# PSUM bank assignment and ordering in the feed-forward quantisation tail: a second transposed copy of tile 0, tile 2's bank and the warm-up matmuls

A Trainium2 kernel in raw Bass, reviewed for correctness before it was run.

## The reference

~~~python
import numpy as np
import jax
import jax.numpy as jnp
def _softmax(x, axis=-1):
    return jax.nn.softmax(x, axis=axis)
def _gelu(x):
    return jax.nn.gelu(x, approximate=True)
def _silu(x):
    return jax.nn.silu(x)
def _sigmoid(x):
    return jax.nn.sigmoid(x)
def _layernorm(x, axis=-1, eps=1e-05):
    m = jnp.mean(x, axis=axis, keepdims=True)
    v = jnp.var(x, axis=axis, keepdims=True)
    return (x - m) / jnp.sqrt(v + eps)
def _scatter_add(tgt, idx, src, axis=0):
    return tgt.at[idx].add(src)
def _segment_sum(src, seg, n):
    return jax.ops.segment_sum(src, seg, n)
kernel_name = 'mk_audio_tower_d1_tok_audfeat2048_r4_dbf379'
def setup_inputs(seed: int=0):
    np.random.seed(seed)
    _w = jnp.asarray
    def _rec_inputs():
        import jax
        import jax.numpy as jnp
        _rk = jax.random.key(seed)
        x = -0.000392918 + 0.999932 * jax.random.normal(jax.random.fold_in(_rk, 1), (64, 125, 64), jnp.float32)
        return x
    x = _rec_inputs()
    def _L0_tok_setup():
        import jax, jax.numpy as jnp
        import numpy as np
        TIN = 16
        FEAT = 64
        IN_DIM = TIN * FEAT
        HDIM = 512
        EPS = 1e-06
        def layer_norm(x, gamma, beta, eps):
            mu = jnp.mean(x, axis=-1, keepdims=True)
            var = jnp.mean(jnp.square(x - mu), axis=-1, keepdims=True)
            return (x - mu) * jax.lax.rsqrt(var + eps) * gamma + beta
        key = jax.random.key(seed)
        ks = jax.random.split(key, 4)
        x = jax.random.normal(ks[0], (64, 1024, FEAT), dtype=jnp.float32)
        W = jax.random.normal(ks[1], (IN_DIM, HDIM), dtype=jnp.float32) / np.sqrt(IN_DIM)
        b = jnp.zeros((HDIM,), dtype=jnp.float32)
        g1 = jnp.ones((IN_DIM,), dtype=jnp.float32)
        b1 = jnp.zeros((IN_DIM,), dtype=jnp.float32)
        g2 = jnp.ones((HDIM,), dtype=jnp.float32)
        b2 = jnp.zeros((HDIM,), dtype=jnp.float32)
        return {'x': x, 'W': W, 'b': b, 'g1': g1, 'b1': b1, 'g2': g2, 'b2': b2}
    _L0_tok_all = _L0_tok_setup()
    _L0_tok_in = {k: v for k, v in _L0_tok_all.items() if k in ('W', 'b', 'g1', 'b1', 'g2', 'b2')}
    del _L0_tok_all
    def _L0_attn_setup():
        import jax, jax.numpy as jnp
        import numpy as np
        import math
        D_MODEL = 512
        N_HEADS = 16
        D_HEAD = 128
        BATCH = 2
        SEQ = 512
        key = jax.random.key(seed)
        ks = jax.random.split(key, 5)
        std = 0.02
        x = jax.random.normal(ks[0], (BATCH, SEQ, D_MODEL), dtype=jnp.float32)
        W_Q = std * jax.random.normal(ks[1], (N_HEADS, D_HEAD, D_MODEL), dtype=jnp.float32)
        W_K = std * jax.random.normal(ks[2], (N_HEADS, D_HEAD, D_MODEL), dtype=jnp.float32)
        W_V = std * jax.random.normal(ks[3], (N_HEADS, D_HEAD, D_MODEL), dtype=jnp.float32)
        W_O = std * jax.random.normal(ks[4], (N_HEADS, D_MODEL, D_HEAD), dtype=jnp.float32)
        return {'x': x, 'W_Q': W_Q, 'W_K': W_K, 'W_V': W_V, 'W_O': W_O}
    _L0_attn_all = _L0_attn_setup()
    _L0_attn_in = {k: v for k, v in _L0_attn_all.items() if k in ('W_Q', 'W_K', 'W_V', 'W_O')}
    del _L0_attn_all
    def _L0_ffn_setup():
        import jax, jax.numpy as jnp
        import numpy as np
        FP8_MAX = 448.0
        SCALE_EPS = 1e-07
        key = jax.random.key(seed)
        k1, k2, k3 = jax.random.split(key, 3)
        in_f, out_f = (512, 512)
        x = jax.random.normal(k1, (4, 1024, in_f), dtype=jnp.float32)
        w_fp32 = jax.random.normal(k2, (out_f, in_f), dtype=jnp.float32) * (1.0 / np.sqrt(in_f))
        weight = w_fp32.astype(jnp.float8_e4m3fn).astype(jnp.float32)
        weight_scale = jnp.ones((), dtype=jnp.float32)
        bound = 1.0 / np.sqrt(in_f)
        bias = jax.random.uniform(k3, (out_f,), dtype=jnp.float32, minval=-bound, maxval=bound)
        return {'x': x, 'weight': weight, 'weight_scale': weight_scale, 'bias': bias}
    _L0_ffn_all = _L0_ffn_setup()
    _L0_ffn_in = {k: v for k, v in _L0_ffn_all.items() if k in ('weight', 'weight_scale', 'bias')}
    del _L0_ffn_all
    return {'x': x, 'L0_tok_W': _L0_tok_in['W'], 'L0_tok_b': _L0_tok_in['b'], 'L0_tok_g1': _L0_tok_in['g1'], 'L0_tok_b1': _L0_tok_in['b1'], 'L0_tok_g2': _L0_tok_in['g2'], 'L0_tok_b2': _L0_tok_in['b2'], 'L0_attn_W_Q': _L0_attn_in['W_Q'], 'L0_attn_W_K': _L0_attn_in['W_K'], 'L0_attn_W_V': _L0_attn_in['W_V'], 'L0_attn_W_O': _L0_attn_in['W_O'], 'L0_ffn_weight': _L0_ffn_in['weight'], 'L0_ffn_weight_scale': _L0_ffn_in['weight_scale'], 'L0_ffn_bias': _L0_ffn_in['bias']}
def reference(x, L0_tok_W, L0_tok_b, L0_tok_g1, L0_tok_b1, L0_tok_g2, L0_tok_b2, L0_attn_W_Q, L0_attn_W_K, L0_attn_W_V, L0_attn_W_O, L0_ffn_weight, L0_ffn_weight_scale, L0_ffn_bias):
    import jax
    import jax.numpy as jnp
    def _L0_tok_ref(x, W, b, g1, b1, g2, b2):
        import jax, jax.numpy as jnp
        import numpy as np
        TIN = 16
        FEAT = 64
        IN_DIM = TIN * FEAT
        HDIM = 512
        EPS = 1e-06
        def layer_norm(x, gamma, beta, eps):
            mu = jnp.mean(x, axis=-1, keepdims=True)
            var = jnp.mean(jnp.square(x - mu), axis=-1, keepdims=True)
            return (x - mu) * jax.lax.rsqrt(var + eps) * gamma + beta
        bsz, T, F = x.shape
        n_patch = T // TIN
        x = x[:, :n_patch * TIN, :].reshape(bsz, n_patch, TIN * F)
        x = layer_norm(x, g1, b1, EPS)
        x = jnp.einsum('bpd,dh->bph', x, W) + b
        return layer_norm(x, g2, b2, EPS)
    def _L0_attn_ref(x, W_Q, W_K, W_V, W_O):
        import jax, jax.numpy as jnp
        import numpy as np
        import math
        D_MODEL = 512
        N_HEADS = 16
        D_HEAD = 128
        BATCH = 2
        SEQ = 512
        d_head = W_Q.shape[1]
        seq_len = x.shape[1]
        scale = 1.0 / math.sqrt(d_head)
        q = jnp.einsum('bsd,hed->bhse', x, W_Q)
        k = jnp.einsum('bsd,hed->bhse', x, W_K)
        v = jnp.einsum('bsd,hed->bhse', x, W_V)
        scores = jnp.einsum('bhse,bhme->bhsm', q, k) * scale
        causal = jnp.triu(jnp.ones((seq_len, seq_len), dtype=bool), k=1)
        scores = jnp.where(causal, jnp.float32(-1000000000.0), scores)
        pattern = jax.nn.softmax(scores, axis=-1)
        z = jnp.einsum('bhsm,bhme->bhse', pattern, v)
        out = jnp.einsum('bhse,hde->bsd', z, W_O)
        return out
    def _L0_ffn_ref(x, weight, weight_scale, bias):
        import jax, jax.numpy as jnp
        import numpy as np
        FP8_MAX = 448.0
        SCALE_EPS = 1e-07
        scale = jnp.maximum(jnp.max(jnp.abs(x)) / FP8_MAX, SCALE_EPS)
        x_q = (x / scale).astype(jnp.float8_e4m3fn).astype(jnp.float32)
        w = weight * weight_scale
        out = jnp.einsum('bsi,oi->bso', x_q, w) + bias
        return out
    h = _L0_tok_ref(x, L0_tok_W, L0_tok_b, L0_tok_g1, L0_tok_b1, L0_tok_g2, L0_tok_b2)
    h = h + _L0_attn_ref(_layernorm(h, axis=-1), L0_attn_W_Q, L0_attn_W_K, L0_attn_W_V, L0_attn_W_O)
    h = h + _L0_ffn_ref(_layernorm(h, axis=-1), L0_ffn_weight, L0_ffn_weight_scale, L0_ffn_bias)
    return h
_drawn_inputs = setup_inputs
def setup_inputs(seed=0):
    import zlib
    import numpy as np
    out = dict(_drawn_inputs(seed))
    spreads = {'L0_tok_b': (0.0, 0.1),
     'L0_tok_g1': (1.0, 0.2),
     'L0_tok_b1': (0.0, 0.1),
     'L0_tok_g2': (1.0, 0.2),
     'L0_tok_b2': (0.0, 0.1)}
    factors = {'L0_ffn_bias': 64.0}
    for name, (base, spread) in spreads.items():
        noise = np.random.default_rng([zlib.crc32(name.encode()), seed]).standard_normal(out[name].shape)
        drawn = base * np.exp(spread * noise) if base else spread * noise
        out[name] = jnp.asarray(drawn.astype(out[name].dtype))
    for name, factor in factors.items():
        out[name] = (out[name] * factor).astype(out[name].dtype)
    return out
~~~

## The kernel before

This version failed with a data race:

~~~text
PsumBankConflict: PSUM bank conflict (core 0): PE WRITE(bank1) and the earlier DVE READ(bank1) both use PSUM bank 1, partitions 0-31, and nothing orders them: the earlier instruction is DVE instruction #299 and engine PE is only synchronized with DVE instructions through #298. Two engines may not access one 2048-byte PSUM bank within the same 32-partition quadrant at the same time, reads included and whether or not their bytes overlap (here partitions 0-127 on DVE and 0-111 on PE): the bank is one single-ported RAM per partition and the hardware does not arbitrate. On trn2 the NEFF runs to completion and NRT reports TRAINIUM_NC_ERROR_TYPE_PSUM_COLLISION (NRT_EXEC_COMPLETED_WITH_ERR, code 1004), a colliding read can return corrupted data and a colliding Activation or DVE write is mostly dropped; measured for every pairing of a PE write, an Activation read or write and a DVE read or write in one block, clean across quadrants and across banks. Order the two with a semaphore wait, or put them on different banks. (neuron-cc's scheduler fences such pairs, in a pass concourse does not run; Tile serializes the accesses to each PSUM bank.)
Prior Instruction I-1995 : DVE TensorReduce wait:S[max_ps]>=1 out=[dt.float32@q_scale_set:[[2, 128], [1, 1]]] in=[dt.float32@bank1_set:[[512, 128], [1, 112]]] op=AluOpType.max axis=AxisListType.X  update:S[dve_step]++1
[cut]
~~~

Parts that the change does not touch are left out, as marked.

~~~python
import math
from contextlib import ExitStack
import concourse.bass as bass
from concourse import mybir
ALU = mybir.AluOpType
ACT = mybir.ActivationFunctionType
AX = mybir.AxisListType
F32 = mybir.dt.float32
F32R = mybir.dt.float32r
BF16 = mybir.dt.bfloat16
BATCH, PATCHES = 64, 7
ROWS = BATCH * PATCHES
IN_DIM = 1024
D = 512
WARM_START, WARM_STATS, WARM_RSTD, WARM_SCALE = 9, 2, 3, 3
HEADS, E = 16, 128
PAIRS = HEADS // 2
TILES = 4
KD_ALL, KD_HALF = D // 128, D // 256
TR = ROWS // TILES
KIN = IN_DIM // 128
PIECES = ((0, 0, KD_HALF), (0, KD_HALF, KD_ALL)) + tuple((t, 0, KD_ALL) for t in range(1, TILES))
RESULTS = tuple((t, slice(0, D)) for t in range(TILES - 1)) + ((TILES - 1, slice(0, D // 2)),
                                                               (TILES - 1, slice(D // 2, D)))
B_LO = 32
TOKW_PIECES = ((0, 2), (2, 4), (4, 6), (6, 8))
KD = D // 128
QKV = 3 * KD * E
WCOLS = QKV + D
SCALE = 1.0 / math.sqrt(E)
LN_EPS, NORM_EPS = 1e-6, 1e-5
ROOTS = {0: LN_EPS, 1: LN_EPS, 2: LN_EPS, 3: LN_EPS, TILES: LN_EPS, 2 * TILES: NORM_EPS, TILES + 1: LN_EPS,
         2 * TILES + 1: NORM_EPS, TILES + 2: LN_EPS, 2 * TILES + 2: NORM_EPS, TILES + 3: LN_EPS,
         2 * TILES + 3: NORM_EPS}
NORM_ROOT = list(ROOTS).index(2 * TILES)
FP8_MAX, SCALE_EPS = 448.0, 1e-7
SHIFT_20 = 2.0 ** 20
QUANTUM_MIN = 1.5 * 2.0 ** (20 - 6)
def audio_tower(nc, patches, tok_w, heads_w, ffn_w, tok_g1, tok_b1, tok_b, tok_g2, tok_b2,
                ffn_scale, ffn_bias, mask, ident, out):
    with ExitStack() as ctx:
        def sb(name, shape, dt=F32):
            return ctx.enter_context(nc.sbuf_tensor(name, shape, dt))
        def sem(name):
            return ctx.enter_context(nc.semaphore(name))
        ident_sb = sb("ident_sb", [128, 128])
        mask_sb = sb("mask_sb", [TR, TILES * TR])
        g1_col = sb("g1_col", [128, KIN])
# ... lines 49 to 58 left out
        h_sb = sb("h_sb", [TR, TILES, D])
        hn_sb = sb("hn_sb", [TR, TILES, D])
        ht_hi = sb("ht_hi", [128, KD, ROWS], F32R)
        ht_lo = sb("ht_lo", [128, KD, ROWS], F32R)
# ... lines 63 to 72 left out
        v_nat = [[x_in[:, 2 * g + s, D:2 * D].rearrange("p (t e) -> p t e", t=TILES) for s in range(2)]
                 for g in range(2)]
        prob = [sb("prob", [TR, ROWS])[:], hn_sb[:, 0, 0:ROWS]]
        prob_t = [sb("prob_t", [TR, ROWS])[:], hn_sb[:, 1, 0:ROWS]]
        z_hi = [sb(f"z_hi{s}", [128, TILES, TR], F32R) for s in range(2)]
        z_lo = [sb(f"z_lo{s}", [128, TILES, TR], F32R) for s in range(2)]
# ... lines 79 to 86 left out
        centred_sb = x_in[:, :, 0:D]
        normed_t = xt[:].rearrange("p a (b r) -> p (a b) r", b=2)
        rounded_t = sb("rounded_t", [128, TILES, KD * TR])
        quantum_t = sb("quantum_t", [128, TILES, KD * TR], BF16)
        NCOL = 4 * TILES
        LAST = 3 * TILES
# ... lines 93 to 107 left out
        q_factor_20 = sb("q_factor_20", [128, 1])
        q_factor = sb("q_factor", [128, 1])
        bank = [ctx.enter_context(nc.psum_tensor(f"bank{i}", [128, 512], F32)) for i in range(4)]
        acc = [ctx.enter_context(nc.psum_tensor(f"acc{t}", [128, D], F32)) for t in range(TILES)]
# ... lines 112 to 144 left out
        qkvw_lo_ok = sem("qkvw_lo_ok")
        outw_hi_ok = sem("outw_hi_ok")
        outw_lo_ok = sem("outw_lo_ok")
        q_ps, k_ps, v_ps = sem("q_ps"), sem("k_ps"), sem("v_ps")
        q_ok, k_ok, vt_ok = sem("q_ok"), sem("k_ok"), sem("vt_ok")
        s_ps = sem("s_ps")
        s_read = sem("s_read")
        shifted = sem("shifted")
        exp_ok = sem("exp_ok")
        prob_ok = sem("prob_ok")
        pt_ps, pt_ok = sem("pt_ps"), sem("pt_ok")
        vn_ps, vn_ok = sem("vn_ps"), sem("vn_ok")
        z_ps, z_hi_ok, z_lo_ok = sem("z_ps"), sem("z_hi_ok"), sem("z_lo_ok")
        o_ps = sem("o_ps")
        turned_ok = sem("turned_ok")
        softmax_step = sem("softmax_step")
        ffnw_scaled = sem("ffnw_scaled")
        ffnw_hi_ok = sem("ffnw_hi_ok")
        ffnw_lo_ok = sem("ffnw_lo_ok")
        ones_ok = sem("ones_ok")
        mean_ok = sem("mean_ok")
        first_mean_ok = sem("first_mean_ok")
        first_variance_ok = sem("first_variance_ok")
        magnitude_ok = sem("magnitude_ok")
        centred = sem("centred")
        last_root_ok = sem("last_root_ok")
        ffn_b_cleared = sem("ffn_b_cleared")
        ffn_b_hi_ok = sem("ffn_b_hi_ok")
        ffn_b_lo_ok = sem("ffn_b_lo_ok")
        last_rstd_ok = sem("last_rstd_ok")
        normed_ok = sem("normed_ok")
        normed_ps = sem("normed_ps")
        y_rest_ok = sem("y_rest_ok")
        normed_t_ok = sem("normed_t_ok")
        row_max_ok = sem("row_max_ok")
        max_ps = sem("max_ps")
        factor_20_ok = sem("factor_20_ok")
        factor_ok = sem("factor_ok")
        quantum_ok = sem("quantum_ok")
        scaled_ok = sem("scaled_ok")
        xq_ok = sem("xq_ok")
        y_ps = sem("y_ps")
        y_ok = sem("y_ok")
        ht_bank = (bank[0], bank[1], bank[3], bank[3])
        block = ctx.enter_context(nc.Block())
        def all_rows(z):
            return z[:].rearrange("p t r -> p (t r)")
        normed_bank = (bank[2], bank[3], bank[0], bank[3])
        def turned_rows(t, c):
            return normed_bank[t][:, c] if t == 0 else normed_t[:, t, c]
        def flat_ffnw(w):
            return w[:].rearrange("p k n -> p (k n)")
        def loop_pairs(eng, step):
            with eng.Fori(0, (PAIRS - 2) // 2) as i:
                step(i * 4 + 2, i * 2 + 1, 1)
                step(i * 4 + 4, i * 2 + 2, 0)
        def by_tile(rows):
            return rows.rearrange("p (t r) -> p t r", t=TILES)
        @block.sync
        def _(sp):
            def load(dst, src, landed):
                sp.dma_start(dst, src).then_inc(landed, 16)
            def load_tokw(i):
                a, b = TOKW_PIECES[i]
                load(tokw_raw[:, a:b, :], tok_w[:, a:b, :], tokw_landed[i])
            for c, landed in ((slice(0, 512), x_landed[0]), (slice(512, IN_DIM), x0_rest_landed)):
                load(x_in[:, 0, c], patches[0][:, c], landed)
            sp.wait_ge(bias_cleared, 2)
            load(tok_b_rows[0:1, :], tok_b[0:1, :], tok_b_landed)
            load(ident_sb[:], ident, ident_landed)
            load(g1_col[:], tok_g1, cols_landed)
            load(b1_col[:], tok_b1, cols_landed)
            load_tokw(0)
            load(x_in[:, 1, :], patches[1], x_landed[1])
            load_tokw(1)
            load_tokw(2)
            load_tokw(3)
            load(x_in[:, 2, :], patches[2], x_landed[2])
            load(x_in[:, 3, :], patches[3], x_landed[3])
            load(g2_row[:], tok_g2.to_broadcast([TR, D]), rows_landed)
            load(b2_row[:], tok_b2.to_broadcast([TR, D]), rows_landed)
            load(mask_sb[:], mask, late_landed)
            load(ffn_scale_col[:], ffn_scale.to_broadcast([128, 1]), late_landed)
# ... lines 228 to 260 left out
            sp.wait_ge(out_stored, 16 * len(RESULTS))
        @block.tensor
        def _(pe):
            def split_product(ps, hi, lo, whi, wlo, first, last):
                nc.tensor.matmul(ps, hi, whi, start=first, stop=False, skip_group_check=True)
                nc.tensor.matmul(ps, hi, wlo, start=False, stop=False, skip_group_check=True)
                return nc.tensor.matmul(ps, lo, whi, start=False, stop=last, skip_group_check=True)
            def keep_warm(n, ps):
                for _ in range(n):
                    nc.tensor.matmul(ps[0:TR, 0:TR], ones_sb[:], ones_sb[:], start=True, stop=True,
                                     skip_group_check=True)
            def patch_transposes(t):
                if t == 0:
                    pe.wait_ge(ident_landed, 16)
                    pe.wait_ge(x0_half_normed, 1)
                else:
                    pe.wait_ge(x_normed, t + 1)
                if t >= 2:
                    pe.wait_ge(xt_ok, KIN * (t - 1))
                for k in range(KIN):
                    if t == 0 and k == KIN // 2:
                        pe.wait_ge(x_normed, 1)
                    b = 2 * (t % 2) + k // 4
                    mm = nc.tensor.transpose(bank[b][:, k % 4 * TR:(k % 4 + 1) * TR],
                                             x_in[:, t, k * 128:(k + 1) * 128], ident_sb[0:TR, 0:TR])
                    if k % 4 == 3:
                        mm.then_inc(xt_ps, 1)
            def begin_with_bias(t):
                nc.tensor.matmul(acc[t][0:TR, :], first_ones[:], tok_b_rows[:], start=True, stop=False,
                                 skip_group_check=True)
            def embed(t, ahead_of):
                for k in range(KIN):
# ... lines 293 to 297 left out
                    pe.wait_ge(xt_ok, KIN * t + k + 1)
                    last = nc.tensor.matmul(acc[t][0:TR, :], xt[:, t % 2, k * TR:(k + 1) * TR], tokw_raw[:, k, :],
                                            start=False, stop=(k == KIN - 1), skip_group_check=True)
                last.then_inc(tok_ps, 1)
            def stream_transposes(t):
                if t == TILES - 1:
                    pe.wait_ge(ht_kept, 1)
                    pe.wait_ge(hn_first_ok, 1)
                else:
                    pe.wait_ge(hn_ok, t + 1)
                if t <= 1:
# ... lines 309 to 311 left out
                for k in range(KD):
                    if t == TILES - 1 and k == KD // 2:
                        pe.wait_ge(hn_ok, t + 1)
                    last = nc.tensor.transpose(ht_bank[t][:, k * TR:(k + 1) * TR],
                                               hn_sb[:, t, k * 128:(k + 1) * 128], ident_sb[0:TR, 0:TR])
                last.then_inc(ht_ps, 1)
            def residual_transpose(c, t):
                pe.wait_ge(h_ok, max(c, t) + 1)
                nc.tensor.matmul(acc[c][:, t * TR:(t + 1) * TR], h_sb[:, t, c * 128:(c + 1) * 128],
                                 ident_sb[0:TR, 0:TR], start=(t == 0), stop=False, is_transpose=True,
                                 skip_group_check=True)
            def residual_turn(t, c):
                return nc.tensor.matmul(acc[t][0:TR, c * 128:(c + 1) * 128], turned[:, c, t * TR:(t + 1) * TR],
                                        ident_sb[:], start=(c == 0), stop=False, is_transpose=True,
                                        skip_group_check=True)
            pe.wait_ge(ones_ok, 1)
            keep_warm(WARM_START, acc[TILES - 1])
            pe.wait_ge(bias_ones_ok, 1)
            pe.wait_ge(tok_b_landed, 16)
# ... lines 331 to 343 left out
            def project(which, ps, s, done=None, rows=slice(0, ROWS), chunks=range(KD)):
                for k in chunks:
                    wh, wl = qkvw_hi[s][:, which, k, :], qkvw_lo[s][:, which, k, :]
                    last = split_product(ps[:, rows], wh, wl, ht_hi[:, k, rows], ht_lo[:, k, rows],
                                         k == 0, k == KD - 1)
                if done is not None:
                    last.then_inc(done, 1)
            def weights_ready(h):
                pe.wait_ge(qkvw_hi_ok, h + 1)
                pe.wait_ge(qkvw_lo_ok, h + 1)
            def prob_transposes(h, s, b):
                pe.wait_ge(prob_ok, h + 1)
                for t in range(TILES):
                    c = slice(t * TR, (t + 1) * TR)
                    last = nc.tensor.transpose(bank[b][0:TR, c], prob[s][:, c], ident_sb[0:TR, 0:TR])
                last.then_inc(pt_ps, 1)
            def weigh_values(h, g, s, b):
                pe.wait_ge(pt_ok, h + 1)
                pe.wait_ge(vn_ok, h + 1)
                for t in range(TILES):
                    c = slice(t * TR, (t + 1) * TR)
                    last = nc.tensor.matmul(bank[b][:, c], v_nat[g][s][:, t, :], prob_t[s][:, c],
                                            start=True, stop=True)
                last.then_inc(z_ps, 1)
            def scores(h, s, b):
                pe.wait_ge(q_ok, h + 1)
                pe.wait_ge(k_ok, h + 1)
                for t in range(TILES):
                    c = slice(t * TR, (t + 1) * TR)
                    last = nc.tensor.matmul(bank[b][0:TR, c], q_t[s][:, c], k_t[s][:, c], start=True, stop=True)
                last.then_inc(s_ps, 1)
            def value_transposes(h, s, b):
                pe.wait_ge(vt_ok, h + 1)
                for t in range(TILES):
                    last = nc.tensor.transpose(bank[b][0:TR, t * E:(t + 1) * E],
                                               v_t[s][:, t * TR:(t + 1) * TR], ident_sb[:])
                last.then_inc(vn_ps, 1)
            def project_out(h, s):
                pe.wait_ge(outw_hi_ok, h + 1)
# ... lines 383 to 389 left out
                for c in range(KD):
                    last = nc.tensor.matmul(acc[c][:, 0:ROWS], outw_hi[s][:, c * 128:(c + 1) * 128],
                                            all_rows(z_lo[s]), start=False, stop=False, skip_group_check=True)
                last.then_inc(o_ps, 1)
            def pair_step(a, p, g):
                weights_ready(a)
# ... lines 396 to 440 left out
            def project_last(which, products, first=False, done=None):
                for k in range(KD):
                    wh, wl = qkvw_hi[0][:, which, k, :], qkvw_lo[0][:, which, k, :]
                    hi, lo = ht_hi[:, k, last_part], ht_lo[:, k, last_part]
                    for w, moving in products(wh, wl, hi, lo):
                        last = nc.tensor.matmul(bank[which][:, last_part], w, moving,
                                                start=first and k == 0 and w is wh, stop=done is not None and k == KD - 1,
                                                skip_group_check=True)
                if done is not None:
                    last.then_inc(done, 1)
            def high(wh, wl, hi, lo):
                return (wh, hi), (wl, hi)
            def low(wh, wl, hi, lo):
                return ((wh, lo),)
            pe.wait_ge(ht_hi_ok, TILES)
            project_last(0, high, first=True)
# ... lines 457 to 513 left out
            turn_rows(2)
            turn_rows(3)
            weigh_values(a, g, 0, 0)
            weigh_values(a + 1, g, 1, 1)
            def rows_of_hi(t, s):
                pe.wait_ge(z_hi_ok, HEADS - 1 + s)
                for w in (outw_hi[s], outw_lo[s]):
                    nc.tensor.matmul(acc[t][0:TR, :], z_hi[s][:, t, :], w[:], start=False, stop=False,
                                     skip_group_check=True)
            def rows_of_lo(t, s):
                pe.wait_ge(z_lo_ok, HEADS - 1 + s)
                last = nc.tensor.matmul(acc[t][0:TR, :], z_lo[s][:, t, :], outw_hi[s][:], start=False,
                                        stop=(s == 1), skip_group_check=True)
                if s == 1:
                    last.then_inc(o_ps, 1)
            pe.wait_ge(outw_hi_ok, HEADS)
            pe.wait_ge(outw_lo_ok, HEADS)
            rows_of_hi(0, 0)
            rows_of_hi(1, 0)
            rows_of_lo(0, 0)
            rows_of_lo(1, 0)
            for t in range(TILES):
                for s in range(0 if t >= 2 else 1, 2):
                    rows_of_hi(t, s)
                    rows_of_lo(t, s)
            def normed_transposes(t):
                pe.wait_ge(normed_ok, t + 1)
                if t == 3:
                    pe.wait_ge(normed_t_ok, 1)
                for k in range(KD):
                    last = nc.tensor.transpose(normed_bank[t][:, k * TR:(k + 1) * TR],
                                               hn_sb[:, t, k * 128:(k + 1) * 128], ident_sb[0:TR, 0:TR])
                last.then_inc(normed_ps, 1)
            def add_bias(t):
                pe.wait_ge(centred, t + 1)
                nc.tensor.matmul(acc[t][0:TR, :], ones_r[:], ffn_b_split[:], start=False, stop=False,
                                 skip_group_check=True)
            def feed_forward(p):
                t, a, b = PIECES[p]
                pe.wait_ge(xq_ok, p + 1)
                for k in range(a, b):
                    for w in (ffnw_hi, ffnw_lo):
                        last = nc.tensor.matmul(acc[t][0:TR, :], xq_t[:, t, k * TR:(k + 1) * TR], w[:, k, :],
                                                start=False, stop=(k == KD - 1 and w is ffnw_lo),
                                                skip_group_check=True)
                if b == KD:
                    last.then_inc(y_ps, 1)
            pe.wait_ge(ffn_b_lo_ok, 1)
            add_bias(0)
            add_bias(1)
            keep_warm(WARM_STATS, bank[0])
            add_bias(2)
            add_bias(3)
            keep_warm(WARM_RSTD, bank[0])
            pe.wait_ge(row_max_ok, 1)
            nc.tensor.matmul(bank[1][:, 0:TR], row_max[:].to_broadcast([TR, 128]), ident_sb[0:TR, 0:TR],
                             start=True, stop=True).then_inc(max_ps, 1)
            normed_transposes(0)
            normed_transposes(1)
            normed_transposes(2)
            keep_warm(WARM_SCALE, bank[1][:, 256:512])
            pe.wait_ge(ffnw_hi_ok, 1)
            pe.wait_ge(ffnw_lo_ok, 1)
            feed_forward(0)
            feed_forward(1)
            normed_transposes(3)
            for p in range(2, len(PIECES)):
                feed_forward(p)
        @block.scalar
        def _(act):
            def hi_part(dst, src):
                return nc.scalar.copy(dst, src)
            def take_root(c):
                i = list(ROOTS).index(c)
                act.wait_ge(variance_ok, i + 1)
                act.wait_ge(eps_ok, len(ROOTS))
                nc.scalar.activation(root[:, i:i + 1], moments[:, c, 1:2], ACT.Sqrt, bias=eps_4[:, i:i + 1],
                                     scale=4.0).then_inc(root_ok, 1)
            def normalise(t, c=slice(0, IN_DIM)):
                act.wait_ge(x_scaled, t + 1)
                nc.scalar.activation(x_in[:, t, c], x_in[:, t, c], ACT.Identity, bias=nmr[:, t:t + 1],
                                     scale=rstd[:, t:t + 1]).then_inc(x_normed, 1)
            def patch_evacuate(t, between=None):
                for half in range(2):
                    if half == 1 and between is not None:
                        between()
                    act.wait_ge(xt_ps, 2 * t + half + 1)
                    if t >= 2 and half == 0:
                        act.wait_ge(tok_ps, t - 1)
                    for k in range(half * KIN // 2, (half + 1) * KIN // 2):
                        nc.scalar.activation(xt[:, t % 2, k * TR:(k + 1) * TR],
                                             bank[2 * (t % 2) + half][:, k % 4 * TR:(k % 4 + 1) * TR],
                                             ACT.Identity, bias=b1_col[:, k:k + 1],
                                             scale=g1_col[:, k:k + 1]).then_inc(xt_ok, 1)
            def normalise_stream(t):
                c = 2 * TILES + t
                act.wait_ge(hn_scaled, t + 1)
                act.wait_ge(h_ok, t + 1)
                nc.scalar.activation(hn_sb[:, t, :], h_sb[:, t, :], ACT.Identity, bias=nmr[:, c:c + 1],
                                     scale=rstd[:, c:c + 1]).then_inc(hn_ok, 1)
            def keep_stream(t):
# ... lines 615 to 731 left out
            nc.scalar.activation(root[:, 0:1], eps_4[:, 0:1], ACT.Sqrt)
            def first_mean():
                act.wait_ge(o_ps, HEADS)
                nc.scalar.activation(hn_sb[:, 0, :], acc[0][0:TR, :], ACT.Identity, scale=1.0 / D,
                                     accum_out=moments[:, LAST, 0:1]).then_inc(first_mean_ok, 1)
            def first_variance():
                act.wait_ge(centred, 1)
                nc.scalar.activation(hn_sb[:, 0, :], centred_sb[:, 0, :], ACT.Square, scale=D ** -0.5,
                                     accum_out=moments[:, LAST, 1:2]).then_inc(first_variance_ok, 1)
            def centre(t):
                if t == 0:
                    act.wait_ge(first_mean_ok, 1)
                else:
                    act.wait_ge(mean_ok, t)
                nc.scalar.activation(centred_sb[:, t, :], acc[t][0:TR, :], ACT.Identity,
                                     bias=moments[:, LAST + t, 0:1], scale=-1.0).then_inc(centred, 1)
            def take_last_roots():
                act.wait_ge(first_variance_ok, 1)
                act.wait_ge(mean_ok, TILES - 1)
                nc.scalar.activation(last_root[:], moments[:, LAST:LAST + TILES, 1], ACT.Sqrt,
                                     bias=eps_4[:, NORM_ROOT:NORM_ROOT + 1], scale=4.0).then_inc(last_root_ok, 1)
            def scale_rows(t):
                act.wait_ge(centred, t + 1)
                act.wait_ge(last_rstd_ok, 1)
                nc.scalar.mul(hn_sb[:, t, :], centred_sb[:, t, :],
                              rstd[:, LAST + t:LAST + t + 1]).then_inc(normed_ok, 1)
            def normed_evacuate(t):
                act.wait_ge(normed_ps, t + 1)
                nc.scalar.copy(normed_t[:, t, :], normed_bank[t][:, 0:KD * TR]).then_inc(normed_t_ok, 1)
            def take_quantum(p):
                t, a, b = PIECES[p]
                c = slice(a * TR, b * TR)
                if t == 0:
                    act.wait_ge(normed_ps, 1)
                else:
                    act.wait_ge(normed_t_ok, t)
                nc.scalar.activation(quantum_t[:, t, c], turned_rows(t, c), ACT.Abs,
                                     scale=q_factor_20[:]).then_inc(quantum_ok, 1)
            def scale_piece(p):
                t, a, b = PIECES[p]
                c = slice(a * TR, b * TR)
                nc.scalar.mul(rounded_t[:, t, c], normed_t[:, t, c], q_factor[:]).then_inc(scaled_ok, 1)
            first_mean()
            centre(0)
            centre(1)
            first_variance()
            centre(2)
            take_last_roots()
            centre(3)
            scale_rows(0)
            scale_rows(1)
            scale_rows(2)
            act.wait_ge(factor_20_ok, 1)
            take_quantum(0)
            take_quantum(1)
            normed_evacuate(1)
            take_quantum(2)
            act.wait_ge(factor_ok, 1)
            scale_piece(2)
            scale_rows(3)
            normed_evacuate(2)
            take_quantum(3)
            normed_evacuate(3)
            take_quantum(4)
            scale_piece(4)
            t, c = RESULTS[-1]
            act.wait_ge(y_ps, t + 1)
            nc.scalar.copy(h_sb[:, t, c], acc[t][0:TR, c]).then_inc(y_rest_ok, 1)
            act.wait_ge(y_rest_ok, 1)
            nc.scalar.dma_start(out[t][:, c], h_sb[:, t, c]).then_inc(out_stored, 16)
        @block.vector
        def _(dve):
            steps = [0]
            def mark(ins):
                steps[0] += 1
                ins.then_inc(dve_step, 1)
                return steps[0]
            def need(step):
                dve.wait_ge(dve_step, step)
            def link(ins):
                need(mark(ins))
            def lo_part(dst, src, hi):
                return nc.vector.tensor_tensor(dst, src, hi.bitcast(F32), ALU.subtract)
            def moments_of(c, parts, rest_landed=None):
                for i, p in enumerate(parts):
                    if i == 1 and rest_landed is not None:
                        dve.wait_ge(rest_landed, 16)
                    last = nc.vector.bn_stats(stats[:, c, i, :], p)
                link(last)
                nc.vector.bn_aggr(moments[:, c, :], stats[:, c, 0:len(parts), :]).then_inc(variance_ok, 1)
            def need_moments(c):
                dve.wait_ge(variance_ok, list(ROOTS).index(c) + 1)
            def rsqrt_from_roots(columns, between=None):
# ... lines 825 to 842 left out
                for c in columns:
                    y, n = rstd[:, c:c + 1], newton[:, c:c + 1]
                    need(done[c])
                    done[c] = mark(nc.vector.scalar_tensor_tensor(out=y, in0=n, scalar=3.0, in1=y,
                                                                  op0=ALU.add, op1=ALU.mult))
                return max(done.values())
            def negative_mean_scaled(c):
                return nc.vector.scalar_tensor_tensor(out=nmr[:, c:c + 1], in0=moments[:, c, 0:1],
                                                      scalar=-1.0, in1=rstd[:, c:c + 1],
                                                      op0=ALU.mult, op1=ALU.mult)
            def patch_moments(t):
                dve.wait_ge(x_landed[t], 16)
                moments_of(t, [x_in[:, t, i * 512:(i + 1) * 512] for i in range(IN_DIM // 512)],
                           x0_rest_landed if t == 0 else None)
            def stream_lo(t):
                dve.wait_ge(ht_hi_ok, t + 1)
                c = slice(t * TR, (t + 1) * TR)
                turned_rows = ht_bank[t][:, 0:KD * TR]
                if t == TILES - 2:
                    dve.wait_ge(ht_kept, 1)
                    turned_rows = v_t[0]
                lo_part(ht_lo[:, :, c], turned_rows.rearrange("p (k r) -> p k r", k=KD),
                        ht_hi[:, :, c]).then_inc(ht_lo_ok, 1)
            def stream_norms(t, own, between=None, patch=None):
                columns = []
                if t is not None:
# ... lines 869 to 872 left out
                    centred_step = mark(nc.vector.scalar_tensor_tensor(
                        out=hn_sb[:, t, :], in0=acc[t][0:TR, :], scalar=moments[:, c, 0:1], in1=g2_row[:],
                        op0=ALU.subtract, op1=ALU.mult))
                    columns.append(c)
# ... lines 877 to 885 left out
                elif own is not None:
                    p = 2 * TILES + own
                    for half, done in enumerate((hn_first_ok, hn_ok)):
                        d = slice(half * D // 2, (half + 1) * D // 2)
                        nc.vector.tensor_scalar(hn_sb[:, own, d], h_sb[:, own, d], moments[:, p, 0:1],
                                                rstd[:, p:p + 1], ALU.subtract, ALU.mult).then_inc(done, 1)
                if t is not None:
                    need(centred_step)
                    nc.vector.scalar_tensor_tensor(out=h_sb[:, t, :], in0=hn_sb[:, t, :],
                                                   scalar=rstd[:, c:c + 1], in1=b2_row[:],
                                                   op0=ALU.mult, op1=ALU.add).then_inc(h_ok, 1)
# ... lines 897 to 927 left out
            stream_norms(1, 0)
            stream_norms(None, 1, between=lambda i: split_qkv(0, 0) if i == 0 else None)
            stream_norms(2, None, between=lambda i: stream_lo(0) if i == 0 else None)
            stream_norms(None, 2, between=lambda i: stream_lo(1) if i == 0 else None)
            stream_norms(3, None)
            stream_norms(None, 3)
            stream_lo(2)
            stream_lo(3)
            def over_keys(col):
                return col[:, :, None].to_broadcast([TR, TILES, TR])
            def softmax_mask(h, s, b):
                dve.wait_ge(s_ps, h + 1)
# ... lines 940 to 1017 left out
            def magnitude(t):
                dve.wait_ge(centred, t + 1)
                return nc.vector.tensor_reduce(tile_max[:, t:t + 1], centred_sb[:, t, :], AX.X, ALU.max,
                                               apply_absolute_value=True)
            def last_moments(t):
                dve.wait_ge(o_ps, HEADS + t)
                link(nc.vector.bn_stats(stats[:, LAST + t, 0, :], acc[t][0:TR, :]))
                nc.vector.bn_aggr(moments[:, LAST + t, :], stats[:, LAST + t, 0:1, :]).then_inc(mean_ok, 1)
            def last_rstds():
# ... lines 1027 to 1031 left out
                dve.wait_ge(last_root_ok, 1)
                link(nc.vector.reciprocal(rs, last_root[:]))
                link(nc.vector.tensor_tensor(n, rs, rs, ALU.mult))
                need(minus_v4)
                link(nc.vector.tensor_tensor(n, n, v, ALU.mult))
                nc.vector.scalar_tensor_tensor(out=rs, in0=n, scalar=3.0, in1=rs,
                                               op0=ALU.add, op1=ALU.mult).then_inc(last_rstd_ok, 1)
            last_moments(1)
            mark(magnitude(0))
            last_moments(2)
            mark(magnitude(1))
            last_moments(3)
            mark(magnitude(2))
            last_rstds()
            link(magnitude(3))
            dve.wait_ge(last_rstd_ok, 1)
            link(nc.vector.tensor_tensor(tile_max[:], tile_max[:], rstd[:, LAST:LAST + TILES], ALU.mult))
            nc.vector.tensor_reduce(row_max[:], tile_max[:], AX.X, ALU.max).then_inc(row_max_ok, 1)
            dve.wait_ge(max_ps, 1)
            link(nc.vector.tensor_reduce(q_scale[:, 0:1], bank[1][:, 0:TR], AX.X, ALU.max))
            link(nc.vector.tensor_scalar(q_scale[:, 1:2], q_scale[:, 0:1], 1.0 / FP8_MAX / SHIFT_20,
                                         SCALE_EPS / SHIFT_20, ALU.mult, ALU.max))
            nc.vector.reciprocal(q_factor_20[:], q_scale[:, 1:2]).then_inc(factor_20_ok, 1)
            dve.wait_ge(factor_20_ok, 1)
            nc.vector.tensor_scalar(q_factor[:], q_factor_20[:], -1.0 / SHIFT_20, None,
                                    ALU.mult).then_inc(factor_ok, 1)
            def round_piece(p):
                t, a, b = PIECES[p]
                c = slice(a * TR, b * TR)
                if p in (0, 1, 3):
                    if t == 0:
                        dve.wait_ge(normed_ps, 1)
                        dve.wait_ge(factor_ok, 1)
                    else:
                        dve.wait_ge(normed_t_ok, t)
                    link(nc.vector.tensor_scalar(rounded_t[:, t, c], turned_rows(t, c), q_factor[:], None,
                                                 ALU.mult))
                else:
                    dve.wait_ge(scaled_ok, p // 2)
                dve.wait_ge(quantum_ok, p + 1)
                link(nc.vector.scalar_tensor_tensor(out=rounded_t[:, t, c], in0=quantum_t[:, t, c],
                                                    scalar=QUANTUM_MIN, in1=rounded_t[:, t, c],
                                                    op0=ALU.max, op1=ALU.add))
                nc.vector.scalar_tensor_tensor(out=xq_t[:, t, c], in0=quantum_t[:, t, c], scalar=QUANTUM_MIN,
                                               in1=rounded_t[:, t, c], op0=ALU.max, op1=ALU.subtract,
                                               reverse1=True).then_inc(xq_ok, 1)
            for p in range(len(PIECES)):
                round_piece(p)
            for t, c in RESULTS[:-1]:
                dve.wait_ge(y_ps, t + 1)
                nc.vector.tensor_copy(h_sb[:, t, c], acc[t][0:TR, c]).then_inc(y_ok, 1)
def kernel(**inputs):
    import numpy as _np
    import concourse.bacc as _bacc
    from concourse import mybir as _mybir
    from concourse.bass_utils import run_bass_kernel_spmd as _run
    a = {k: _np.asarray(v) for k, v in inputs.items()}
    c = _np.ascontiguousarray
    x = a["x"]
    def chunked(w):
        return w.reshape(w.shape[0] // 128, 128, w.shape[1]).transpose(1, 0, 2)
    def head_in(w):
        return w.reshape(HEADS, E, KD, 128).transpose(0, 3, 2, 1).reshape(HEADS, 128, KD * E)
    heads = _np.concatenate([head_in(a["L0_attn_W_Q"]), head_in(a["L0_attn_W_K"]),
                             head_in(a["L0_attn_W_V"]), a["L0_attn_W_O"].transpose(0, 2, 1)], axis=2)
    r = _np.arange(TR)
    own = (r[:, None] // PATCHES) == (r[None, :] // PATCHES)
    later = r[None, :] > r[:, None]
    mask = _np.where(own, _np.where(later, -1e9, 0.0), -1e30).astype(_np.float32)
    tok_b = _np.zeros((B_LO + 1, D), dtype=_np.float32)
    tok_b[0] = tok_b[B_LO] = a["L0_tok_b"].reshape(D)
    arrays = {
# ... lines 1104 to 1114 left out
        "mask": c(_np.tile(mask, (1, TILES))),
# ... lines 1116 to 1118 left out
    args = [nc.dram_tensor(n, v.shape, _mybir.dt.from_np(v.dtype), kind="ExternalInput").ap()
            for n, v in arrays.items()]
    out = nc.dram_tensor("out", (TILES, TR, D), _mybir.dt.float32, kind="ExternalOutput").ap()
    audio_tower(nc, *args, out)
    res = _run(nc, [arrays], core_ids=[0])
    return res.results[0]["out"].reshape(BATCH, PATCHES, D)
~~~

## The change

The change gives each reader of tile 0's transposed rows in the quantisation tail a PSUM bank of its own. Tile 0's normalised rows are transposed twice, into bank 2 for the vector engine's rounding and into bank 0 for the scalar engine's quantum, so the two engines can work on the tile at the same time. Tile 2's transposes move to bank 1. The warm-up matmuls on that bank now wait for `factor_20_ok`, which follows the vector engine's read of the maximum.

~~~diff
--- before.py
+++ after.py
@@ -174,8 +174,9 @@
         last_rstd_ok = sem("last_rstd_ok")
         normed_ok = sem("normed_ok")
         normed_ps = sem("normed_ps")
         y_rest_ok = sem("y_rest_ok")
+        first_twin_ps = sem("first_twin_ps")
         normed_t_ok = sem("normed_t_ok")
         row_max_ok = sem("row_max_ok")
         max_ps = sem("max_ps")
         factor_20_ok = sem("factor_20_ok")
@@ -188,11 +189,9 @@
         ht_bank = (bank[0], bank[1], bank[3], bank[3])
         block = ctx.enter_context(nc.Block())
         def all_rows(z):
             return z[:].rearrange("p t r -> p (t r)")
-        normed_bank = (bank[2], bank[3], bank[0], bank[3])
-        def turned_rows(t, c):
-            return normed_bank[t][:, c] if t == 0 else normed_t[:, t, c]
+        normed_bank = (bank[2], bank[3], bank[1], bank[3])
         def flat_ffnw(w):
             return w[:].rearrange("p k n -> p (k n)")
         def loop_pairs(eng, step):
             with eng.Fori(0, (PAIRS - 2) // 2) as i:
@@ -543,8 +542,13 @@
                 for k in range(KD):
                     last = nc.tensor.transpose(normed_bank[t][:, k * TR:(k + 1) * TR],
                                                hn_sb[:, t, k * 128:(k + 1) * 128], ident_sb[0:TR, 0:TR])
                 last.then_inc(normed_ps, 1)
+            def first_twin_transposes():
+                for k in range(KD):
+                    last = nc.tensor.transpose(bank[0][:, k * TR:(k + 1) * TR],
+                                               hn_sb[:, 0, k * 128:(k + 1) * 128], ident_sb[0:TR, 0:TR])
+                last.then_inc(first_twin_ps, 1)
             def add_bias(t):
                 pe.wait_ge(centred, t + 1)
                 nc.tensor.matmul(acc[t][0:TR, :], ones_r[:], ffn_b_split[:], start=False, stop=False,
                                  skip_group_check=True)
@@ -568,11 +572,13 @@
             pe.wait_ge(row_max_ok, 1)
             nc.tensor.matmul(bank[1][:, 0:TR], row_max[:].to_broadcast([TR, 128]), ident_sb[0:TR, 0:TR],
                              start=True, stop=True).then_inc(max_ps, 1)
             normed_transposes(0)
+            first_twin_transposes()
             normed_transposes(1)
+            pe.wait_ge(factor_20_ok, 1)
+            keep_warm(WARM_SCALE, bank[1])
             normed_transposes(2)
-            keep_warm(WARM_SCALE, bank[1][:, 256:512])
             pe.wait_ge(ffnw_hi_ok, 1)
             pe.wait_ge(ffnw_lo_ok, 1)
             feed_forward(0)
             feed_forward(1)
@@ -761,12 +767,12 @@
             def take_quantum(p):
                 t, a, b = PIECES[p]
                 c = slice(a * TR, b * TR)
                 if t == 0:
-                    act.wait_ge(normed_ps, 1)
+                    act.wait_ge(first_twin_ps, 1)
                 else:
                     act.wait_ge(normed_t_ok, t)
-                nc.scalar.activation(quantum_t[:, t, c], turned_rows(t, c), ACT.Abs,
+                nc.scalar.activation(quantum_t[:, t, c], bank[0][:, c] if t == 0 else normed_t[:, t, c], ACT.Abs,
                                      scale=q_factor_20[:]).then_inc(quantum_ok, 1)
             def scale_piece(p):
                 t, a, b = PIECES[p]
                 c = slice(a * TR, b * TR)
@@ -1063,9 +1069,9 @@
                         dve.wait_ge(normed_ps, 1)
                         dve.wait_ge(factor_ok, 1)
                     else:
                         dve.wait_ge(normed_t_ok, t)
-                    link(nc.vector.tensor_scalar(rounded_t[:, t, c], turned_rows(t, c), q_factor[:], None,
+                    link(nc.vector.tensor_scalar(rounded_t[:, t, c], bank[2][:, c] if t == 0 else normed_t[:, t, c], q_factor[:], None,
                                                  ALU.mult))
                 else:
                     dve.wait_ge(scaled_ok, p // 2)
                 dve.wait_ge(quantum_ok, p + 1)
~~~

## The check

The check is the build for the chip, then a run in the instruction-level simulator with its race detector on. The run must end, and the outputs must be finite and agree with the reference within bounds. The ways it can end:

A. it passes
B. a data race: two accesses to the same memory (SBUF, PSUM or DRAM) that nothing orders, a PSUM bank conflict among them
C. a semaphore race: a wait that different increments can meet, or an increment or clear that is not ordered with a wait and can change what the wait sees
D. deadlock or hang: instructions wait on each other for ever, whether the build finds the cycle, the simulator stops, or the run times out
E. NaN or inf turns up in an output or on the way
F. wrong values: finite, but they differ from the reference by more than the check allows
G. a read of memory that was never written or still holds another tile's data, or an access out of bounds
H. the build refuses the kernel: no space, an operand or instruction that the hardware rules do not allow, or a check of the builder such as low-precision accumulation
I. the chip stops the program with an error

## The review, before the run

**The reported conflict, bank 1.** PE writes the maximum, and DVE reads it with `tensor_reduce(q_scale[:, 0:1], bank[1][:, 0:TR], ...)`. That read is linked through `dve_step`, then comes a linked `tensor_scalar`, then the reciprocal that increments `factor_20_ok`. PE now executes `pe.wait_ge(factor_20_ok, 1)` before `keep_warm(WARM_SCALE, bank[1])` and `normed_transposes(2)`, so both writes follow the read. ACT reads bank 1 only after `normed_ps >= 3`, and PE does not write it again. Closed.

**Bank 0.** The `keep_warm` writes and the twin transposes are in PE order. ACT's two `take_quantum` reads wait for `first_twin_ps >= 1`. Tile 2 no longer uses this bank, so no later PE write meets those reads. The twin fills columns 0 to 447, exactly what pieces 0 and 1 read. The earlier z readers are closed by the `z_hi_ok` and `z_lo_ok` waits.

**Bank 2.** PE writes it once in this tail. Only DVE reads it, after `normed_ps >= 1`. The former ACT and DVE sharing is gone.

**Bank 3.** Tile 3's transposes wait for `normed_t_ok >= 1`, which is ACT's evacuation of tile 1. Closed.

**Deadlock.** `factor_20_ok` needs only `max_ps`, which PE issues earlier. ACT's `normed_ps >= 2` is met before PE blocks on `factor_20_ok`. `feed_forward(0)` and `feed_forward(1)` need `quantum_ok` 1 and 2, which ACT produces from the twin. `normed_ok >= 4` comes from `scale_rows(3)`, which needs `factor_ok` and no later PE work. No cycle.

**Counts.** `quantum_ok` reaches 5 in piece order and `scaled_ok` reaches 2. `normed_ps` reaches 4 and `normed_t_ok` reaches 3. `first_twin_ps` has one producer. These agree with their waits.

**Data.** The twin reads `hn_sb[:, 0]` after PE has waited for `normed_ok >= 1`, and nothing rewrites that row block. Both copies hold the same values. Shapes are [128, 224] per piece on both sides. Numerics are unchanged.

**acc[0] to acc[2].** `centre(t)` waits for `mean_ok` after DVE's `bn_stats`, and `add_bias(t)` waits for `centred`. The final copies of these three are made by DVE alone.

**Least trusted: the last result, acc[3].** `RESULTS` splits tile 3 into columns 0 to 255 and 256 to 511. DVE takes the first half: `dve.wait_ge(y_ps, t + 1)` with t = 3, then `tensor_copy(h_sb[:, t, c], acc[t][0:TR, c])`. ACT takes the second half: `act.wait_ge(y_ps, t + 1)`, also 4, then `nc.scalar.copy(h_sb[:, t, c], acc[t][0:TR, c])`.

`acc[3]` is [128, 512] fp32, which is 2048 bytes per partition, so both halves lie in one bank. Both reads cover partitions 0 to 111. Both engines are released by the same PE increment, and neither waits for the other afterwards. `y_rest_ok` is waited on only by ACT in the code shown, and ACT never waits for `y_ok`.

The earlier message states that reads are included and that bytes need not overlap. It also shows that the detector judges by synchronisation, not by timing. The Trainium skill's PSUM page says the same of a ScalarE read beside a VectorE read at disjoint columns. The twin copy removes exactly this kind of read pair on bank 2, but the pair on `acc[3]` remains. A wait by ACT on `y_ok >= 4`, or giving both halves to one engine, would order it.

The run should pass the repaired region and stop at the final evacuation.

Chances: A 13%, B 79%, C 1%, D 2%, E 1%, F 2%, G 1%, H 1%, I 0%.

Forecast: B

## The result

The version failed with a data race.

~~~text
PsumBankConflict: PSUM bank conflict (core 0): Activation READ(acc3) and the earlier DVE READ(acc3) both use PSUM bank 7, partitions 0-31, and nothing orders them: the earlier instruction is DVE instruction #319 and engine Activation is only synchronized with DVE instructions through #315. Two engines may not access one 2048-byte PSUM bank within the same 32-partition quadrant at the same time, reads included and whether or not their bytes overlap (here partitions 0-111 on DVE and 0-111 on Activation): the bank is one single-ported RAM per partition and the hardware does not arbitrate. On trn2 the NEFF runs to completion and NRT reports TRAINIUM_NC_ERROR_TYPE_PSUM_COLLISION (NRT_EXEC_COMPLETED_WITH_ERR, code 1004), a colliding read can return corrupted data and a colliding Activation or DVE write is mostly dropped; measured for every pairing of a PE write, an Activation read or write and a DVE read or write in one block, clean across quadrants and across banks. Order the two with a semaphore wait, or put them on different banks. (neuron-cc's scheduler fences such pairs, in a pass concourse does not run; Tile serializes the accesses to each PSUM bank.)
Prior Instruction I-2047 : DVE TensorCopy wait:S[y_ps]>=4 out=[dt.float32@h_sb_set+1536:[[2048, 112], [1, 256]]] in=[dt.float32@acc3_set:[[512, 112], [1, 256]]]  update:S[y_ok]++1
Current Instruction I-1520 : ACT TensorCopy wait:S[y_ps]>=4 out=[dt.float32@h_sb_set+1792:[[2048, 112], [1, 256]]] in=[dt.float32@acc3_set+256:[[512, 112], [1, 256]]]  update:S[y_rest_ok]++1
~~~

## The repair

A later version passed the same check. Against the failing version:

~~~diff
--- before.py
+++ after.py
@@ -168,19 +168,18 @@
         magnitude_ok = sem("magnitude_ok")
         centred = sem("centred")
         last_root_ok = sem("last_root_ok")
         ffn_b_cleared = sem("ffn_b_cleared")
         ffn_b_hi_ok = sem("ffn_b_hi_ok")
         ffn_b_lo_ok = sem("ffn_b_lo_ok")
         last_rstd_ok = sem("last_rstd_ok")
         normed_ok = sem("normed_ok")
         normed_ps = sem("normed_ps")
-        y_rest_ok = sem("y_rest_ok")
         first_twin_ps = sem("first_twin_ps")
         normed_t_ok = sem("normed_t_ok")
         row_max_ok = sem("row_max_ok")
         max_ps = sem("max_ps")
         factor_20_ok = sem("factor_20_ok")
         factor_ok = sem("factor_ok")
         quantum_ok = sem("quantum_ok")
         scaled_ok = sem("scaled_ok")
         xq_ok = sem("xq_ok")
@@ -765,19 +764,20 @@
                 act.wait_ge(normed_ps, t + 1)
                 nc.scalar.copy(normed_t[:, t, :], normed_bank[t][:, 0:KD * TR]).then_inc(normed_t_ok, 1)
             def take_quantum(p):
                 t, a, b = PIECES[p]
                 c = slice(a * TR, b * TR)
                 if t == 0:
                     act.wait_ge(first_twin_ps, 1)
                 else:
                     act.wait_ge(normed_t_ok, t)
-                nc.scalar.activation(quantum_t[:, t, c], bank[0][:, c] if t == 0 else normed_t[:, t, c], ACT.Abs,
+                turned_rows = bank[0][:, c] if t == 0 else normed_t[:, t, c]
+                nc.scalar.activation(quantum_t[:, t, c], turned_rows, ACT.Abs,
                                      scale=q_factor_20[:]).then_inc(quantum_ok, 1)
             def scale_piece(p):
                 t, a, b = PIECES[p]
                 c = slice(a * TR, b * TR)
                 nc.scalar.mul(rounded_t[:, t, c], normed_t[:, t, c], q_factor[:]).then_inc(scaled_ok, 1)
             first_mean()
             centre(0)
             centre(1)
             first_variance()
@@ -795,21 +795,19 @@
             act.wait_ge(factor_ok, 1)
             scale_piece(2)
             scale_rows(3)
             normed_evacuate(2)
             take_quantum(3)
             normed_evacuate(3)
             take_quantum(4)
             scale_piece(4)
             t, c = RESULTS[-1]
-            act.wait_ge(y_ps, t + 1)
-            nc.scalar.copy(h_sb[:, t, c], acc[t][0:TR, c]).then_inc(y_rest_ok, 1)
-            act.wait_ge(y_rest_ok, 1)
+            act.wait_ge(y_ok, len(RESULTS))
             nc.scalar.dma_start(out[t][:, c], h_sb[:, t, c]).then_inc(out_stored, 16)
         @block.vector
         def _(dve):
             steps = [0]
             def mark(ins):
                 steps[0] += 1
                 ins.then_inc(dve_step, 1)
                 return steps[0]
             def need(step):
@@ -1064,32 +1062,32 @@
             def round_piece(p):
                 t, a, b = PIECES[p]
                 c = slice(a * TR, b * TR)
                 if p in (0, 1, 3):
                     if t == 0:
                         dve.wait_ge(normed_ps, 1)
                         dve.wait_ge(factor_ok, 1)
                     else:
                         dve.wait_ge(normed_t_ok, t)
-                    link(nc.vector.tensor_scalar(rounded_t[:, t, c], bank[2][:, c] if t == 0 else normed_t[:, t, c], q_factor[:], None,
-                                                 ALU.mult))
+                    turned_rows = bank[2][:, c] if t == 0 else normed_t[:, t, c]
+                    link(nc.vector.tensor_scalar(rounded_t[:, t, c], turned_rows, q_factor[:], None, ALU.mult))
                 else:
                     dve.wait_ge(scaled_ok, p // 2)
                 dve.wait_ge(quantum_ok, p + 1)
                 link(nc.vector.scalar_tensor_tensor(out=rounded_t[:, t, c], in0=quantum_t[:, t, c],
                                                     scalar=QUANTUM_MIN, in1=rounded_t[:, t, c],
                                                     op0=ALU.max, op1=ALU.add))
                 nc.vector.scalar_tensor_tensor(out=xq_t[:, t, c], in0=quantum_t[:, t, c], scalar=QUANTUM_MIN,
                                                in1=rounded_t[:, t, c], op0=ALU.max, op1=ALU.subtract,
                                                reverse1=True).then_inc(xq_ok, 1)
             for p in range(len(PIECES)):
                 round_piece(p)
-            for t, c in RESULTS[:-1]:
+            for t, c in RESULTS:
                 dve.wait_ge(y_ps, t + 1)
                 nc.vector.tensor_copy(h_sb[:, t, c], acc[t][0:TR, c]).then_inc(y_ok, 1)
 def kernel(**inputs):
     import numpy as _np
     import concourse.bacc as _bacc
     from concourse import mybir as _mybir
     from concourse.bass_utils import run_bass_kernel_spmd as _run
     a = {k: _np.asarray(v) for k, v in inputs.items()}
     c = _np.ascontiguousarray
~~~

## Which parts matter

Each of these was run through the same check:

- the repair without its part at lines 177 to 177 (from `y_rest_ok = sem("y_rest_ok")`) of the failing version: passed the check
- the repair without its part at lines 774 to 774 (from `nc.scalar.activation(quantum_t[:, t, c], bank[0][:, c] if t == 0 else `) of the failing version: passed the check
- the repair without its part at lines 1073 to 1074 (from `link(nc.vector.tensor_scalar(rounded_t[:, t, c], bank[2][:, c] if t ==`) of the failing version: passed the check
- only the part of the repair at lines 804 to 806 (from `act.wait_ge(y_ps, t + 1)`) of the failing version: deadlocked ("DeadlockException: Deadlock detected! / simulate(): machine quiescent with 5 timeline(s) still parked — deadlock: /   core 0 I-1520: parked on SemWait { wait: SyncWait { sync_type: semaphore, id: 192, ant_name: Some("y_ok"), wait_mode: sem_ge_imm, wait_value: Some(5), wait_reg: None }, receive_overhead_ns: 4 }")
- the repair without its part at lines 1086 to 1086 (from `for t, c in RESULTS[:-1]:`) of the failing version: deadlocked ("DeadlockException: Deadlock detected! / simulate(): machine quiescent with 5 timeline(s) still parked — deadlock: /   core 0 I-1520: parked on SemWait { wait: SyncWait { sync_type: semaphore, id: 191, ant_name: Some("y_ok"), wait_mode: sem_ge_imm, wait_value: Some(5), wait_reg: None }, receive_overhead_ns: 4 }")
- only the part of the repair at lines 774 to 774 (from `nc.scalar.activation(quantum_t[:, t, c], bank[0][:, c] if t == 0 else `) of the failing version: failed with a data race, as before

## Why

**The fault.** Two engines read one PSUM bank and nothing orders them. `RESULTS` splits tile 3 into columns 0–255 and 256–511 of `acc[3]`. DVE copies the first half in the last trip of `for t, c in RESULTS[:-1]:`. ACT copies the second half with `nc.scalar.copy(h_sb[:, t, c], acc[t][0:TR, c])`.

`acc[3]` is `[128, D]` fp32, 2048 bytes per partition, so both halves share one bank, bank 7 in the message. Both reads cover partitions 0–111. Each waits only for `y_ps >= 4`, the increment of PE's last `feed_forward`.

**The numbers in the message.** The earlier failure calls the `q_scale` reduction DVE instruction #299, and the change adds no DVE instruction.

- The scale, the reciprocal and `q_factor` are #300 to #302.
- `round_piece` issues 3, 3, 2, 3 and 2 instructions, so the last write of `xq_t` is #315.
- The four copies of `RESULTS[:-1]` are #316 to #319.

PE's last `feed_forward` waited for `xq_ok >= 5`, which #315 supplies. Through `y_ps >= 4`, ACT therefore knows of DVE's work up to #315 and no further. The copy of `acc[3]` is #319, as reported.

Both copies stand unchanged in the version before. That run reported the bank 1 conflict, which comes earlier in the kernel. Once bank 1 was ordered, the pair on `acc[3]` was reported.

**The repair.** Two parts do the work.

- `for t, c in RESULTS:` makes DVE copy all five pieces, so `y_ok` reaches 5.
- On ACT, the copy and both its waits give way to `act.wait_ge(y_ok, len(RESULTS))` before the last store.

ACT no longer copies from `acc[3]`, so the final read has no second reader; ACT's earlier read, in `centre(3)`, waits for `mean_ok` after DVE's `bn_stats`. This cures the fault; it does not merely silence the check. The wait for 5 also orders the store after DVE's write of the last half of tile 3 in `h_sb`.

**What the runs of parts decide.** The ACT part needs the DVE loop part. With only the ACT part, the run deadlocks; the repair without the DVE loop part deadlocks too.

In both, the waiter is `act.wait_ge(y_ok, len(RESULTS))`, just before ACT's last `dma_start`. The holder would be the increments in DVE's closing loop, still over `RESULTS[:-1]`. That loop makes four increments, and no DVE code follows it. In the code shown nothing else raises `y_ok`, so ACT waits for 5 for ever. Five timelines are parked in all. The quoted text names only I-1520, so which the others are is not shown.

The DVE loop part alone was not run. It would leave ACT's read of `acc[3]` in place.

Three parts have nothing to do with the fault. The repair passes without removing `y_rest_ok`, and without either rewrite to a local `turned_rows`. The rewrite at line 774 alone leaves the race as it was.

**Not settled.** Keeping the split and making ACT wait for `y_ok >= 4` before its copy should also order the pair; not run. No run shows whether the second transposed copy of tile 0 was needed.

## On a chip

Yes, if the two copies overlap in time. The Trainium skill's PSUM page measures a ScalarE read beside a VectorE read of one bank and quadrant, at disjoint columns too: the run ends with status 1004 and the colliding reads mostly return wrong data. Both copies here are released by the same `y_ps` increment, so overlap is likely, but no chip run is shown.

## The review in hindsight

The review was right, and named the very pair of reads that the tool reported. The deciding step was to carry the search past the edited lines to the end of the kernel, and there to compare waits: "Both engines are released by the same PE increment, and neither waits for the other afterwards." It had already worked out that `acc[3]` fills exactly one 2048-byte bank, so disjoint columns give no protection.

It also took from the earlier message that reads count and that the detector judges by synchronisation.

Two small flaws. First, "The earlier z readers are closed by the `z_hi_ok` and `z_lo_ok` waits" rests on increments in lines left out above, so it was an inference stated as a check. Second, "`centre(t)` waits for `mean_ok`" does not hold for tile 0: `centre(0)` waits for `first_mean_ok`. Neither affected the forecast.

Its alternative cure, ACT waiting for `y_ok >= 4`, was not run. Its other one, giving both halves to one engine, is the repair.

## What to carry to other kernels

When a bank conflict has been repaired, list every other PSUM tile that two engines touch, in code the change leaves alone too: a report names one pair, and a later pair can stand behind it. Splitting the columns of one bank between the vector and scalar engines does not separate them, and waiting for the same producer does not order them against each other. When work moves from one engine to another, change the increments and the wait together; here the wait without the increments deadlocked, and the increments without the wait were not run.
